# A change to a kernel

A Trainium2 kernel in raw Bass. Each change is traced through the code before it is run; then its result is given, and at the end why.

## The inputs

From the reference program:

~~~python
kernel_name = 'mk_adj_resnorm_d1_adj_r2_cad4e9'
_drawn_inputs = setup_inputs
def setup_inputs(seed: int=0):
    np.random.seed(seed)
    _w = jnp.asarray
    def _rec_inputs():
        import jax
        import jax.numpy as jnp
        _gk = jax.random.key(seed)
        x = -0.0002928 + 1 * jax.random.normal(jax.random.fold_in(_gk, 1), (4096, 256), jnp.float32)
        _a = jax.random.bernoulli(jax.random.fold_in(_gk, 2), 0.000488281, (4096, 4096))
        _af = _a.astype(jnp.float32)
        adj = _af
        return (x, adj)
    x, adj = _rec_inputs()
    def _L0_gnn_setup():
        import jax, jax.numpy as jnp
        import numpy as np
        SIZE_U = 2048
        SIZE_V = 2048
        N = SIZE_U + SIZE_V
        C_IN = 256
        C_OUT = 256
        EDGE_P = 0.005
        LEAKY_SLOPE = 0.01
        def _xavier_uniform(key, shape):
            fan_in, fan_out = shape
            lim = float(np.sqrt(6.0 / (fan_in + fan_out)))
            return jax.random.uniform(key, shape, jnp.float32, minval=-lim, maxval=lim)
        key = jax.random.key(seed)
        k1, k2, k3, k4 = jax.random.split(key, 4)
        x = jax.random.normal(k1, (N, C_IN), jnp.float32)
        adj = (jax.random.uniform(k2, (N, N)) < EDGE_P).astype(jnp.float32)
        weightr = _xavier_uniform(k3, (C_IN, C_OUT))
        weightd = _xavier_uniform(k4, (C_IN, C_OUT))
        bias = jnp.zeros((C_OUT,), jnp.float32)
        return {'x': x, 'adj': adj, 'weightr': weightr, 'weightd': weightd, 'bias': bias}
    _L0_gnn_all = _L0_gnn_setup()
    _L0_gnn_in = {k: v for k, v in _L0_gnn_all.items() if k in ('weightr', 'weightd', 'bias')}
    del _L0_gnn_all
    return {'x': x, 'adj': adj, 'L0_gnn_weightr': _L0_gnn_in['weightr'], 'L0_gnn_weightd': _L0_gnn_in['weightd'], 'L0_gnn_bias': _L0_gnn_in['bias']}
def setup_inputs(seed=0):
    import zlib
    import numpy as np
    out = dict(_drawn_inputs(seed))
    spreads = {'L0_gnn_bias': (0.0, 0.1)}
    factors = {}
    for name, (base, spread) in spreads.items():
        noise = np.random.default_rng([zlib.crc32(name.encode()), seed]).standard_normal(out[name].shape)
        drawn = base * np.exp(spread * noise) if base else spread * noise
        out[name] = jnp.asarray(drawn.astype(out[name].dtype))
    for name, factor in factors.items():
        out[name] = (out[name] * factor).astype(out[name].dtype)
    return out
~~~

## The kernel

This version passes the check below. Parts that the changes do not touch are left out, as marked.

~~~python
import concourse.bass as bass
from concourse import mybir
from contextlib import ExitStack
N = 4096
C = 256
P = 128
TILES = N // P
HALF = TILES // 2
KC = C // P
GROUP = 4
GROUPS = TILES // GROUP
SLOPE = 0.01
EPS = 1e-5
WIDTHS = (1280, 1408, 1408)
NS = len(WIDTHS)
STARTS = tuple(sum(WIDTHS[:s]) for s in range(NS))
K = 8
KS = K + 1
PAY = K + 2
ROW = N + NS * K
BATCH = 4
BATCHES = TILES // BATCH
BP = BATCH * NS
RAW = 3
CAP = 4
LIST_LAG = 6
# ... lines 27 to 38 stand in the diff
    todo = {R: [0, 1] for R in range(0, TILES, 2)}
    order, visits = [], []
    for t in range(TILES):
        now, seen = [], []
        for R, left in todo.items():
            near = [s for s in left if t >= max(table_at[s], lists_at[R])]
            if near == [0] and lists_at[R] >= table_at[1]:
                near = []
            if near and len(now) + 2 * len(near) <= CAP:
                now += [(R + v, s) for v in range(2) for s in near]
                seen += [(R + v, tuple(near)) for v in range(2)]
                todo[R] = [s for s in left if s not in near]
        order.append(now)
        visits.append(seen)
    full = [R + v for R, left in todo.items() if left for v in range(2)]
    rest = [R for R in range(TILES) if R not in full]
    ends = rest + full
    first = [(R, s) for R in full for s in todo[R // 2 * 2]]
    late = first[:2] + [(R, NS - 1) for R in rest] + first[2:] + [(R, NS - 1) for R in full]
    lasts = {R: (*todo[R // 2 * 2], NS - 1) for R in ends}
    return order, late, visits, ends, lasts
def sparse_path(nc, ctx, x, adj, wr, wd, bias, out, flag):
    f32 = mybir.dt.float32
    f16 = mybir.dt.float16
    bf16 = mybir.dt.bfloat16
    u32 = mybir.dt.uint32
    ALU = mybir.AluOpType
    ACT = mybir.ActivationFunctionType
    AX = mybir.AxisListType
    def sb(name, shape, dt=f32):
        return ctx.enter_context(nc.sbuf_tensor("s_" + name, shape, dt))
    def sem(name):
        return ctx.enter_context(nc.semaphore("s_" + name))
    GATHERS, LATE, VISITS, ENDS, LASTS = make_plan()
    N_EARLY = sum(map(len, VISITS))
    def visits_of(t):
        return VISITS[t] if 0 <= t < TILES else []
    stage_segs = [visit for now in VISITS for visit in now] + [(R, LASTS[R]) for R in ENDS]
    earlier = [max((m for m in range(k) if stage_segs[m][0] == R), default=-1) for k, (R, _) in enumerate(stage_segs)]
    stage_of = {(R, s): k for k, (R, segs) in enumerate(stage_segs) for s in segs}
    ringed = [g for now in GATHERS + [LATE] for g in now]
    place = {g: n for n, g in enumerate(ringed)}
    built = [(R, s) for R, segs in stage_segs for s in segs]
# ... lines 82 to 87 stand in the diff
    acc = sb("acc", [P, TILES, C])
    ring = sb("ring", [P, RING, C])
    spread = sb("spread", [P, S_RING, P])
    junk = sb("junk", [P, ROW], bf16)
    x_early = sb("x_early", [P, 2, BATCH, C])
    x_cols = sb("x_cols", [P, 2, 2 * KC, P])
    weights = sb("weights", [P, 2, KC, C])
    bias_rows = sb("bias_rows", [P, C])
    ident = sb("ident", [P, P])
    ones = sb("ones", [P, P])
    before = sb("before", [P, P], f16)
    minus_next = sb("minus_next", [P, P], f16)
    lane_cells = sb("lane_cells", [P, P, BP], f16)
# ... lines 101 to 107 stand in the diff
    valid = sb("valid", [P, BP, K], f16)
    pay = sb("pay", [P, BP, PAY + 1], f16)
    steps = sb("steps", [P, BP, PAY + 1], f16)
    reach = sb("reach", [P, P, BP], f16)
    mask = sb("mask", [P, BP, KS])
    kk = sb("kk", [P, BP])
    count = sb("count", [P, TILES * NS], f16)
    start = sb("start", [P, TILES * NS], f16)
# ... lines 116 to 121 stand in the diff
    marks = sb("marks", [P, 4])
    stats = sb("stats", [P, Z_PAIRS, 24])
# ... lines 124 to 129 stand in the diff
    starts_ps = list_bank[:, 0:BP]
    steps_cols = list_bank[:, 64:64 + BP * (PAY + 1)]
    lane_cols = list_bank[:, 256:256 + BP * (PAY + 1)].rearrange("p (b k) -> p b k", k=PAY + 1)
    raw_ld = [[sem(f"raw_ld{b}{s}") for s in range(NS)] for b in range(RAW)]
# ... lines 134 to 143 stand in the diff
    reach_ok, steps_ok, lane_ps, lane_ok = sem("reach_ok"), sem("steps_ok"), sem("lane_ps"), sem("lane_ok")
    ring_ld = [sem(f"ring_ld{k}") for k in range(RING)]
    spread_ok, y_ps, acc_ok, u_ok = sem("spread_ok"), sem("y_ps"), sem("acc_ok"), sem("u_ok")
    root_ok, diag_ok = sem("root_ok"), sem("diag_ok")
    var_ok, rstd_ok, shift_ok, y_ok = sem("var_ok"), sem("rstd_ok"), sem("shift_ok"), sem("y_ok")
    stored = [sem(f"stored{k}") for k in range(Z_PAIRS)]
# ... lines 150 to 156 stand in the diff
        return raw[:, b, first * C:(first + m) * C]
    def y_pair(k):
        return y_banks[(N_EARLY + 2 * k) % Y_BUFS // 2][:, :]
    def y_ps_of(k):
        return y_banks[k % Y_BUFS // 2][:, k % 2 * C:(k % 2 + 1) * C]
    def stat(k, n, m=1):
        return stats[:, k % Z_PAIRS, n:n + m]
    def stat_group(q, n, m):
        ks = GROUPS_END[q]
        first = ks[0] % Z_PAIRS
        return stats[:, first:first + len(ks), n:n + m]
    def z_pair(k, v=0, m=2):
        first = (2 * (k % Z_PAIRS) + v) * C
        return raw[:, 1, first:first + m * C]
    def seg_cols(t, s, more=0):
        first = STARTS[s] + s * K
        return raw[:, t % RAW, first:first + WIDTHS[s] + more]
    def rows_of(R, s):
        n = place[R, s]
        return ring[:, n % RING, :], ring_ld[n % RING], 16 * (n // RING + 1)
    def cells_of(j):
        return slice(j * BP, (j + 1) * BP)
# ... lines 179 to 185 stand in the diff
            def load_x(g):
                sp.dma_start(x_early[:, g % 2], x_v[:, g * BATCH:(g + 1) * BATCH, :]).then_inc(x_ld[g % 2], 16)
            def load_w(s, w):
                sp.dma_start(weights[:, s], w.rearrange("(k p) n -> p k n", p=P)).then_inc(w_ld[s], 16)
            load_x(0)
            for t in range(TILES):
                if t >= RAW:
                    sp.wait_ge(sum_ok, t - RAW + 1)
                    sp.wait_ge(find_ok, t - RAW + 1)
                for s in range(NS):
                    sp.dma_start(seg_cols(t, s), adj[t * P:(t + 1) * P, STARTS[s]:STARTS[s] + WIDTHS[s]]).then_inc(
                        raw_ld[t % RAW][s], 16)
                if t == 0:
                    load_w(0, wr)
                if t == 2:
                    load_w(1, wd)
                    sp.wait_ge(consts, N_CONSTS)
                    for s in range(NS):
                        sp.dma_start(tables[s][WIDTHS[s]:WIDTHS[s] + 1, :], zeros[:, :]).then_inc(zero_st, 16)
                    sp.dma_start(bias_rows[:, :], bias.partition_broadcast(P)).then_inc(bias_ld, 16)
                g = t // BATCH + 1
                if t % BATCH == 0 and g < BATCHES:
# ... lines 208 to 229 stand in the diff
        def _(act):
            def turn_out(m):
                act.wait_ge(xT_ps, m + 1)
                if m >= 2:
                    act.wait_ge(h_ps, m - 1)
                nc.scalar.copy(x_cols[:, m % 2].rearrange("p k r -> p (k r)"), xT_bank[:, :]).then_inc(xT_ok, 1)
            def scale_rows(m):
                act.wait_ge(pow_ok, m + 1)
                act.wait_ge(h_ps, m + 1)
                for v in range(2):
                    t = 2 * m + v
                    nc.scalar.activation(acc[:, t, :], h_banks[m % 2][:, v * C:(v + 1) * C], ACT.Copy,
                                         scale=dinv[:, t:t + 1]).then_inc(g_ok, 1)
            def store_rows(m):
                act.wait_ge(g_ok, 2 * m + 2)
                for t in (2 * m, 2 * m + 1):
                    act.dma_start(table_rows(t), acc[:, t, :]).then_inc(row_st[m], 16)
# ... lines 247 to 253 stand in the diff
                        act.wait_ge(sum_ok, t)
                    nc.scalar.activation(junk[:, :], raw[:, t % RAW, :], ACT.Abs,
                                         accum_out=sums[:, t:t + 1]).then_inc(sum_ok, 1)
                m = t // 2
                if t % 2 == 0 and 1 <= m <= TILES // 2:
                    scale_rows(m - 1)
                if t % 2 == 1 and m + 1 < TILES // 2:
                    turn_out(m + 1)
                if t % 2 == 0 and 1 <= m <= TILES // 2:
                    store_rows(m - 1)
                for R, _ in visits_of(t - 3):
                    act.wait_ge(y_ps, stage // 2 * 2 + 2)
                    act.wait_ge(row_st[R // 2], 32)
# ... lines 267 to 273 stand in the diff
                    act.wait_ge(stored[k % Z_PAIRS], 16 * (k // Z_PAIRS))
                nc.scalar.copy(z_pair(k), y_pair(k)).then_inc(u_ok, 1)
            def normal(k):
                act.wait_ge(shift_ok, group_of[k] + 1)
                for v in range(2):
# ... lines 279 to 289 stand in the diff
                g = 2 * m // BATCH
                pe.wait_ge(x_ld[g % 2], 16 * (g // 2 + 1))
                if m >= 1:
                    pe.wait_ge(xT_ok, m)
                for v in range(2):
                    for k in range(KC):
                        i = nc.tensor.transpose(xT_bank[:, (v * KC + k) * P:(v * KC + k + 1) * P],
                                                x_early[:, g % 2, 2 * m % BATCH + v, k * P:(k + 1) * P], ident[:, :])
                i.then_inc(xT_ps, 1)
            def make_rows(m):
                side = m // (HALF // 2)
                pe.wait_ge(w_ld[side], 16)
                pe.wait_ge(xT_ok, m + 1)
                if m >= 2:
                    pe.wait_ge(g_ok, 2 * m - 2)
                for v in range(2):
                    for k in range(KC):
                        i = nc.tensor.matmul(h_banks[m % 2][:, v * C:(v + 1) * C], x_cols[:, m % 2, v * KC + k, :],
                                             weights[:, side, k, :], start=(k == 0), stop=(k == KC - 1))
                i.then_inc(h_ps, 1)
            def starts_batch(j):
                pe.wait_ge(count_ok, j + 1)
                if j >= 1:
                    pe.wait_ge(lane_ok, j)
                nc.tensor.matmul(starts_ps, before[:, :], count[:, cells_of(j)],
                                 start=True, stop=True).then_inc(start_ps, 1)
            def steps_batch(j):
                pe.wait_ge(pay_ok, j + 1)
                nc.tensor.matmul(steps_cols, minus_next[:, :], pay[:, :, :].rearrange("p b k -> p (b k)"),
                                 start=True, stop=True).then_inc(steps_ps, 1)
            def lanes_batch(j):
                pe.wait_ge(reach_ok, j + 1)
                pe.wait_ge(steps_ok, j + 1)
                for b in range(BP):
                    i = nc.tensor.matmul(lane_cols[:, b, :], reach[:, :, b], steps[:, b, :], start=True, stop=True)
                i.then_inc(lane_ps, 1)
            def add_rows(k):
                R, segs = stage_segs[k]
                if k >= Y_BUFS and k % 2 == 0:
                    if k - Y_BUFS < N_EARLY:
                        pe.wait_ge(acc_ok, k - Y_BUFS + 2)
                    else:
                        pe.wait_ge(u_ok, (k - Y_BUFS - N_EARLY) // 2 + 1)
                if k == 0:
                    pe.wait_ge(bias_ld, 16)
                if earlier[k] >= 0:
                    pe.wait_ge(acc_ok, earlier[k] + 1)
                else:
# ... lines 338 to 344 stand in the diff
                for s in segs:
                    rows, landed, value = rows_of(R, s)
                    pe.wait_ge(landed, value)
                    i = nc.tensor.matmul(y_ps_of(k), spread[:, built_at[R, s] % S_RING, :], rows,
                                         start=False, stop=s == segs[-1], skip_group_check=True)
                i.then_inc(y_ps, 1)
            pe.wait_ge(consts, N_CONSTS)
            turn_x(0)
            stage = 0
            for t in range(TILES + AFTER):
                j = t // BATCH - 1
                if t % BATCH == 1 and 0 <= j < BATCHES:
                    lanes_batch(j)
                if t % 2 == 0 and t < TILES:
                    make_rows(t // 2)
                if t % BATCH == 0 and 0 <= j < BATCHES:
                    starts_batch(j)
                if t % 2 == 0 and t + 2 < TILES:
                    turn_x(t // 2 + 1)
                if t % BATCH == 0 and 0 <= j < BATCHES:
                    steps_batch(j)
                for _ in visits_of(t - 2):
                    add_rows(stage)
# ... lines 368 to 370 left out
            while stage < len(stage_segs):
                add_rows(stage)
                stage += 1
        @block.gpsimd
        def _(pool):
            nc.gpsimd.memset(ident[:, :], 0.0).then_inc(consts, 1)
            nc.gpsimd.memset(before[:, :], 1.0).then_inc(consts, 1)
            nc.gpsimd.memset(minus_next[:, :], 0.0).then_inc(consts, 1)
            for s in range(NS):
                first = STARTS[s] + s * K + WIDTHS[s]
                i = nc.gpsimd.memset(raw[:, :, first:first + K], 1.0)
# ... lines 382 to 389 left out
            nc.gpsimd.memset(half_neg[:, :], -0.5).then_inc(consts, 1)
            pool.wait_ge(consts, 9)
            nc.gpsimd.affine_select(out=ident[:, :], in_=ident[:, :], compare_op=ALU.not_equal, fill=1.0, base=0,
# ... lines 393 to 403 left out
            tables_seen = 0
            def gather(R, s):
                nonlocal lists_seen, tables_seen
                if R // BATCH + 1 > lists_seen:
                    lists_seen = R // BATCH + 1
                    pool.wait_ge(lane_ok, lists_seen)
                if tables_seen == 0:
                    pool.wait_ge(zero_st, 16 * NS)
                pairs = (STARTS[s] + WIDTHS[s] + P) // (2 * P)
                for m in range(tables_seen, pairs):
                    pool.wait_ge(row_st[m], 32)
                tables_seen = max(tables_seen, pairs)
                rows, landed, _ = rows_of(R, s)
                if place[R, s] >= RING:
                    pool.wait_ge(y_ps, stage_of[ringed[place[R, s] - RING]] + 1)
                nc.gpsimd.indirect_dma_start(
                    rows, None, tables[s],
                    bass.IndirectOffsetOnAxis(ap=lane_idx[:, R * NS + s:R * NS + s + 1], axis=0)).then_inc(landed, 16)
            def make_diag(k):
                n = first_no[k]
                R = stage_segs[k][0]
                pool.wait_ge(root_ok, R // 2 + 1)
                if n >= DIAGS:
# ... lines 427 to 452 stand in the diff
                nc.gpsimd.tensor_tensor(stat_group(q, 18, 2), stat_group(q, 16, 2),
                                        half_neg[:, 0:2 * m].rearrange("p (k v) -> p k v", v=2),
# ... lines 455 to 466 stand in the diff
                finish(ended)
                ended += 1
        @block.vector
        def _(dve):
            links = [0]
            def then(i):
                links[0] += 1
                i.then_inc(link, 1)
                dve.wait_ge(link, links[0])
            nc.vector.memset(ones[:, :], 1.0)
            for s in range(NS):
                nc.vector.memset(widths[:, :, s], float(WIDTHS[s]))
                i = nc.vector.memset(pay[:, s::NS, K:K + 1], float(WIDTHS[s]))
            then(i)
            dve.wait_ge(consts, N_CONSTS)
            then(nc.vector.tensor_scalar(pay[:, :, K + 2], own_lane[:, :].broadcast_to([P, BP]), 1.0, None, ALU.mult))
            def find(t, s):
                dve.wait_ge(raw_ld[t % RAW][s], 16 * (t // RAW + 1))
                return nc.vector.max_index(found[:, t // BATCH % 2, t % BATCH, s, :], ones[:, 0:K], seg_cols(t, s, K))
            def count_batch(j):
                if j >= 1:
                    dve.wait_ge(steps_ps, j)
                    dve.wait_ge(start_ps, j)
                cells = found[:, j % 2].rearrange("p b s k -> p (b s) k")
                limit = widths[:, :, :].rearrange("p b s -> p (b s)").unsqueeze(2).broadcast_to([P, BP, K])
                nc.vector.tensor_tensor(valid[:, :, :], cells, limit, ALU.is_lt)
                then(nc.vector.tensor_tensor(pay[:, :, 0:K], cells, limit, ALU.min))
                with nc.allow_low_precision("counts up to 8"):
                    nc.vector.tensor_reduce(count[:, cells_of(j)], valid[:, :, :], AX.X, ALU.add).then_inc(count_ok, 1)
            def starts_of(j):
                dve.wait_ge(start_ps, j + 1)
                then(nc.vector.tensor_copy(start[:, cells_of(j)], starts_ps))
                nc.vector.tensor_scalar(pay[:, :, K + 1], start[:, cells_of(j)], -1.0, None, ALU.mult).then_inc(pay_ok, 1)
# ... lines 500 to 508 left out
            def lanes_of(j):
                dve.wait_ge(lane_ps, j + 1)
                nc.vector.tensor_copy(lane_row[:, cells_of(j)], lane_cols[:, :, K + 2])
                then(nc.vector.tensor_scalar(kk[:, :], lane_cols[:, :, K + 1], own_lane[:, :], float(K),
                                             ALU.add, ALU.min))
                then(nc.vector.tensor_tensor(mask[:, :, :], slots[:, :].unsqueeze(1).broadcast_to([P, BP, KS]),
                                             kk[:, :].unsqueeze(2).broadcast_to([P, BP, KS]), ALU.is_equal))
                then(nc.vector.tensor_tensor(mask[:, :, :], mask[:, :, :], lane_cols[:, :, 0:KS], ALU.mult))
                with nc.allow_low_precision("whole numbers up to 1408"):
                    nc.vector.tensor_reduce(lane_idx[:, cells_of(j)], mask[:, :, :], AX.X, ALU.add).then_inc(lane_ok, 1)
            n_built = 0
            def build(k):
                nonlocal n_built
                R, segs = stage_segs[k]
                dve.wait_ge(lane_ok, R // BATCH + 1)
                for s in segs:
                    if n_built >= S_RING:
                        dve.wait_ge(y_ps, stage_of[built[n_built - S_RING]] + 1)
                    nc.vector.tensor_scalar(spread[:, n_built % S_RING, :], lanes32[:, :],
                                            lane_row[:, R * NS + s:R * NS + s + 1], None,
                                            ALU.is_equal).then_inc(spread_ok, 1)
                    n_built += 1
            stage = 0
            for t in range(TILES + 1):
                j = t // BATCH - 1
                for s in range(NS):
                    if t < TILES:
                        i = find(t, s)
                        if s == NS - 1:
                            i.then_inc(find_ok, 1)
                    if t % BATCH == 0 and 0 <= j < BATCHES and s == 0:
                        starts_of(j)
                        reach_of(j)
                    if t % BATCH == 0 and 0 <= j < BATCHES and s == 1:
                        steps_of(j)
                    if t % BATCH == 1 and 0 <= j < BATCHES and s == 1:
                        lanes_of(j)
                for _ in visits_of(t - 1):
                    build(stage)
                    stage += 1
                if t % BATCH == BATCH - 1:
                    dve.wait_ge(find_ok, t + 1)
                    count_batch(t // BATCH)
            dve.wait_ge(count_ok, BATCHES)
# ... lines 553 to 560 stand in the diff
            then(nc.vector.tensor_tensor(checks[:, :], start[:, :], count[:, :], ALU.add))
            then(nc.vector.tensor_reduce(marks[:, 1:2], checks[:, :], AX.X, ALU.max))
            then(nc.vector.tensor_scalar(marks[:, 1:2], marks[:, 1:2], float(P), None, ALU.is_gt))
            then(nc.vector.tensor_scalar(marks[:, 0:1], marks[:, 0:1], 1.0, None, ALU.is_lt))
            dve.wait_ge(lane_ok, BATCHES)
            nc.vector.tensor_tensor(marks[:, 2:3], marks[:, 0:1], marks[:, 1:2], ALU.max).then_inc(bad_ok, 1)
# ... lines 567 to 583 stand in the diff
                                                       z_pair(k, v, 1), ALU.mult, ALU.add)
                then(i)
# ... lines 586 to 591 stand in the diff
            def means(q, which):
                return stat_group(q, 12, 4).rearrange("p k (v t) -> p k v t", t=2)[:, :, :, which]
            def shift(q):
# ... lines 595 to 619 stand in the diff
    f32 = mybir.dt.float32
    ALU = mybir.AluOpType
    ACT = mybir.ActivationFunctionType
    AX = mybir.AxisListType
    def sb(name, shape):
        return ctx.enter_context(nc.sbuf_tensor("g_" + name, shape, f32))
    def pb(name, shape):
        return ctx.enter_context(nc.psum_tensor("g_" + name, shape, f32))
    def sem(name):
        return ctx.enter_context(nc.semaphore("g_" + name))
    adj_rows = [sb(f"adj_rows{u}", [P, N]) for u in range(2)]
    x_rows = [sb(f"x_rows{u}", [P, C]) for u in range(2)]
    x_cols = [sb(f"x_cols{u}", [P, KC * P]) for u in range(2)]
    adj_cols = [sb(f"adj_cols{u}", [P, GROUP * P]) for u in range(2)]
    weights = sb("weights", [P, 2, KC, C])
    feats = sb("feats", [P, TILES, C])
    bias_rows = sb("bias_rows", [P, C])
    ident = sb("ident", [P, P])
    deg = sb("deg", [P, 4])
    dinv = sb("dinv", [P, TILES])
    minus_half = sb("minus_half", [P, 1])
    z = sb("z", [P, 4, C])
    stats = sb("stats", [P, 16])
    y = [sb(f"y{u}", [P, C]) for u in range(2)]
    cols_ps = [pb(f"cols_ps{u}", [P, GROUP * P]) for u in range(2)]
    prod_ps = [pb(f"prod_ps{u}", [P, C]) for u in range(2)]
    const_ld = sem("const_ld")
    ident_ok = sem("ident_ok")
    a_ld = [sem(f"a_ld{u}") for u in range(2)]
    a_xT_ps = sem("a_xT_ps")
    a_xT = sem("a_xT")
    a_prod = sem("a_prod")
    a_deg = sem("a_deg")
    a_pow = sem("a_pow")
    a_feat = sem("a_feat")
    dve_step = sem("dve_step")
    b_ld = [sem(f"b_ld{u}") for u in range(2)]
    b_T_ps = sem("b_T_ps")
    b_T = sem("b_T")
    b_prod = sem("b_prod")
    b_read = sem("b_read")
    b_var = sem("b_var")
    b_rstd = sem("b_rstd")
    b_y = sem("b_y")
    b_st = [sem(f"b_st{u}") for u in range(2)]
    LINKS_A = 3
    LINKS_B = 6
    with nc.Block() as block:
        @block.sync
        def _(sp):
            for s, w in enumerate((wr, wd)):
                sp.dma_start(weights[:, s], w.rearrange("(k p) n -> p k n", p=P)).then_inc(const_ld, 16)
            sp.dma_start(bias_rows[:, :], bias.partition_broadcast(P)).then_inc(const_ld, 16)
            def load(rows, ld):
                for u, r in enumerate(rows):
                    sp.dma_start(x_rows[u][:, :], x[bass.ds(r * P, P), :]).then_inc(ld[u], 16)
                    sp.dma_start(adj_rows[u][:, :], adj[bass.ds(r * P, P), :]).then_inc(ld[u], 16)
            load((0, 1), a_ld)
            with sp.Fori(1, TILES // 2) as pair:
                i = pair * 2
                sp.wait_ge(a_feat, i)
                load((i, i + 1), a_ld)
            sp.wait_ge(a_feat, TILES)
            load((0, 1), b_ld)
            with sp.Fori(1, TILES // 2) as pair:
                i = pair * 2
                sp.wait_ge(b_read, i)
                load((i, i + 1), b_ld)
        @block.scalar
        def _(act):
# ... lines 690 to 700 left out
        @block.tensor
        def _(pe):
            pe.wait_ge(ident_ok, 3)
            pe.wait_ge(const_ld, 48)
            for s in range(2):
                with pe.Fori(s * HALF // 2, (s + 1) * HALF // 2) as pair:
                    i = pair * 2
                    for u in range(2):
                        pe.wait_ge(a_ld[u], i * 16 + 32)
                        for k in range(KC):
                            t = nc.tensor.transpose(cols_ps[u][:, k * P:(k + 1) * P],
                                                    x_rows[u][:, k * P:(k + 1) * P], ident[:, :])
# ... lines 713 to 719 left out
            def transposes(u, g):
                for j in range(GROUP):
                    c = g * GROUP + j
                    t = nc.tensor.transpose(cols_ps[g % 2][:, j * P:(j + 1) * P],
                                            adj_rows[u][:, c * P:(c + 1) * P], ident[:, :])
# ... lines 725 to 739 left out
        @block.gpsimd
        def _(pool):
            nc.gpsimd.memset(minus_half[:, :], -0.5).then_inc(ident_ok, 1)
            nc.gpsimd.memset(ident[:, :], 0.0).then_inc(ident_ok, 1)
            pool.wait_ge(ident_ok, 2)
            nc.gpsimd.affine_select(out=ident[:, :], in_=ident[:, :], compare_op=ALU.not_equal, fill=1.0, base=0,
                                    pattern=[[-1, P]], channel_multiplier=1).then_inc(ident_ok, 1)
            with pool.Fori(0, TILES // 2) as pair:
                i = pair * 2
                for u in range(2):
                    pool.wait_ge(a_deg, i + u + 1)
                    nc.gpsimd.tensor_tensor(deg[:, 2:3], deg[:, 1:2], minus_half[:, :], ALU.pow).then_inc(a_pow, 1)
            with pool.Fori(0, TILES // 2) as pair:
                i = pair * 2
                for u in range(2):
                    pool.wait_ge(b_var, i + u + 1)
                    nc.gpsimd.tensor_tensor(stats[:, 13:14], stats[:, 12:13], minus_half[:, :],
                                            ALU.pow).then_inc(b_rstd, 1)
# ... lines 758 to 761 left out
        @block.vector
        def _(dve):
            with dve.Fori(0, TILES // 2) as pair:
                i = pair * 2
                for u in range(2):
# ... lines 767 to 773 left out
                    link(nc.vector.reduce_sum(deg[:, 0:1], adj_rows[u][:, :], axis=AX.X))
                    nc.vector.tensor_scalar(deg[:, 1:2], deg[:, 0:1], 1.0, 1e-38, ALU.add, ALU.max).then_inc(a_deg, 1)
                    link(nc.vector.tensor_scalar(deg[:, 3:4], deg[:, 0:1], 1.0, 0.0, ALU.add, ALU.is_gt))
                    dve.wait_ge(a_pow, t + 1)
                    link(nc.vector.tensor_tensor(dinv[:, bass.ds(t, 1)], deg[:, 2:3], deg[:, 3:4], ALU.mult))
                    dve.wait_ge(a_prod, t + 1)
                    nc.vector.tensor_scalar(feats[:, bass.ds(t, 1), :], prod_ps[u][:, :], dinv[:, bass.ds(t, 1)],
                                            None, ALU.mult).then_inc(a_feat, 1)
            dve.wait_ge(const_ld, 48)
            with dve.Fori(0, TILES // 2) as pair:
                i = pair * 2
                for u in range(2):
# ... lines 786 to 792 left out
                    link(nc.vector.tensor_tensor(z[:, 0, :], prod_ps[u][:, :], feats[:, bass.ds(t, 1), :], ALU.add))
                    link(nc.vector.scalar_tensor_tensor(z[:, 1, :], z[:, 0, :], dinv[:, bass.ds(t, 1)],
                                                        bias_rows[:, :], ALU.mult, ALU.add))
                    link(nc.vector.scalar_tensor_tensor(z[:, 2, :], z[:, 1, :], SLOPE, z[:, 1, :], ALU.mult, ALU.max))
                    dve.wait_ge(b_ld[u], i * 16 + 32)
                    nc.vector.tensor_tensor(z[:, 3, :], z[:, 2, :], x_rows[u][:, :], ALU.add).then_inc(b_read, 1)
                    dve.wait_ge(b_read, t + 1)
                    link(nc.vector.bn_stats(stats[:, 0:6], z[:, 3, :]))
                    nc.vector.tensor_tensor(stats[:, 6:8], stats[:, 1:3], stats[:, 4:6], ALU.add)
                    link(nc.vector.tensor_tensor(stats[:, 8:9], stats[:, 1:2], stats[:, 4:5], ALU.subtract))
                    nc.vector.tensor_scalar(stats[:, 9:10], stats[:, 6:7], 0.5, None, ALU.mult)
                    nc.vector.tensor_scalar(stats[:, 11:12], stats[:, 7:8], 1.0 / C, EPS, ALU.mult, ALU.add)
                    link(nc.vector.tensor_tensor(stats[:, 10:11], stats[:, 8:9], stats[:, 8:9], ALU.mult))
                    nc.vector.scalar_tensor_tensor(stats[:, 12:13], stats[:, 10:11], 0.25, stats[:, 11:12],
                                                   ALU.mult, ALU.add).then_inc(b_var, 1)
                    dve.wait_ge(b_rstd, t + 1)
                    nc.vector.tensor_scalar(y[u][:, :], z[:, 3, :], stats[:, 9:10], stats[:, 13:14],
                                            ALU.subtract, ALU.mult).then_inc(b_y, 1)
# ... lines 811 to 819 left out
def kernel(**inputs):
# ... lines 821 to 826 left out
    for name in _INS:
        a = _np.ascontiguousarray(inputs[name])
        arrays[f"in_{name}_dram"] = a
        args.append(nc.dram_tensor(f"in_{name}_dram", a.shape, _mybir.dt.from_np(a.dtype), kind="ExternalInput").ap())
    args.append(nc.dram_tensor("out_0_dram", (N, C), _mybir.dt.float32, kind="ExternalOutput").ap())
# ... lines 832 to 834 left out
~~~

## The check

Each version is built for the chip and then run in the instruction-level simulator with its race detector on. The run must end, and the outputs must be finite and agree with the reference within bounds. A version can fail by a data race, a semaphore race, a deadlock, NaN or inf, wrong values, a read of memory that it has not written, or a refusal by the build. The simulator fills memory that was never written with NaN and refuses most reads of bytes that still belong to an earlier tile.

## Change 1, to the kernel above

~~~diff
--- before.py
+++ after.py
@@ -27,12 +27,14 @@
 TABLE_LAG = 3
 RING = 40
 S_RING = 20
-DIAGS = 4
+DIAGS = 8
+DIAG_AHEAD = 2
 Y_BUFS = 8
 AFTER = 3
 Z_PAIRS = 8
-U_AHEAD = 5
-S_AHEAD = 8
+U_AHEAD = 2
+S_AHEAD = 12
+X_AHEAD = 8
 def make_plan():
     lists_at = [BATCH * (R // BATCH) + LIST_LAG for R in range(TILES)]
     table_at = [(STARTS[s] + WIDTHS[s]) // P + TABLE_LAG - 1 for s in range(NS)]
@@ -82,6 +84,10 @@
     built_at = {g: n for n, g in enumerate(built)}
     firsts = [k for k, m in enumerate(earlier) if m < 0]
     first_no = {k: n for n, k in enumerate(firsts)}
+    EARLY_DIAGS = sum(k < N_EARLY for k in firsts)
+    stages_at = [0]
+    for now in VISITS:
+        stages_at.append(stages_at[-1] + len(now))
     built_upto = [max(built_at[R, s] for s in segs) + 1 for R, segs in stage_segs]
     tables = [nc.dram_tensor(f"rows{s}", [WIDTHS[s] + 1, C], f32, kind="Internal").ap() for s in range(NS)]
     raw = sb("raw", [P, RAW, ROW])
@@ -101,7 +107,7 @@
     lanes32 = sb("lanes32", [P, P])
     slots = sb("slots", [P, KS])
     own_lane = sb("own_lane", [P, 1])
-    half_neg = sb("half_neg", [P, 4])
+    half_neg = sb("half_neg", [P, 8])
     zeros = sb("zeros", [1, C])
     widths = sb("widths", [P, BATCH, NS])
     found = sb("found", [P, 2, BATCH, NS, K], u32)
@@ -116,6 +122,7 @@
     lane_row = sb("lane_row", [P, TILES * NS])
     lane_idx = sb("lane_idx", [P, TILES * NS], u32)
     sums = sb("sums", [P, TILES])
+    parts = sb("parts", [P, NS + 1])
     deg = sb("deg", [P, TILES])
     dinv = sb("dinv", [P, TILES])
     checks = sb("checks", [P, TILES * NS])
@@ -124,6 +131,7 @@
     root = sb("root", [P, TILES])
     diag = sb("diag", [P, DIAGS, P])
     HALF_X = TILES // 2
+    assert ENDS == list(range(TILES))
     xT_bank, h_even, h_odd, list_bank, *y_banks = [
         ctx.enter_context(nc.psum_tensor(f"s_bank{k}", [P, 512], f32)) for k in range(8)]
     h_banks = (h_even, h_odd)
@@ -134,10 +142,11 @@
     x_ld = [sem(f"x_ld{g}") for g in range(2)]
     w_ld = [sem(f"w_ld{k}") for k in range(2)]
     bias_ld, zero_st = sem("bias_ld"), sem("zero_st")
-    xl_ld = [sem(f"xl_ld{k}") for k in range(2)]
+    xl_ld = [sem(f"xl_ld{k}") for k in range(X_AHEAD)]
     row_st = [sem(f"row_st{t}") for t in range(TILES // 2)]
     consts = sem("consts")
     sum_ok, find_ok = sem("sum_ok"), sem("find_ok")
+    parts_ok, two_ok, end_diag = sem("parts_ok"), sem("two_ok"), sem("end_diag")
     deg_ok, pow_ok = sem("deg_ok"), sem("pow_ok")
     xT_ps, xT_ok, h_ps, g_ok = sem("xT_ps"), sem("xT_ok"), sem("h_ps"), sem("g_ok")
     count_ok, start_ps, pay_ok, steps_ps = sem("count_ok"), sem("start_ps"), sem("pay_ok"), sem("steps_ps")
@@ -150,7 +159,7 @@
     link, bad_ok, bad_ps, flag_ok = sem("link"), sem("bad_ok"), sem("bad_ps"), sem("flag_ok")
     N_CONSTS = 14
     PAIRS = TILES // 2
-    GROUPS_END = [(2 * q, 2 * q + 1) for q in range(TILES // 4 - 1)] + [(TILES // 2 - 2,), (TILES // 2 - 1,)]
+    GROUPS_END = [(0, 1, 2, 3), (4, 5, 6, 7), (8, 9, 10, 11), (12, 13), (14,), (15,)]
     group_of = {k: q for q, ks in enumerate(GROUPS_END) for k in ks}
     def x_late(n, m=2):
         b, first = (2, n) if n < HALF_X else (0, n - HALF_X)
@@ -179,7 +188,7 @@
     def table_rows(t):
         s = max(s for s in range(NS) if STARTS[s] <= t * P)
         return tables[s][t * P - STARTS[s]:(t + 1) * P - STARTS[s], :]
-    with nc.Block() as block:
+    with nc.Block(no_gpsimd_drain=True) as block:
         @block.sync
         def _(sp):
             x_v = x.rearrange("(t p) n -> p t n", p=P)
@@ -208,22 +217,23 @@
                     if g >= 2:
                         sp.wait_ge(xT_ps, BATCH // 2 * (g - 1))
                     load_x(g)
-            for part in range(2):
-                sp.wait_ge(sum_ok, TILES - 2 + part)
-                sp.wait_ge(find_ok, TILES - 2 + part)
-                n = part * HALF_X
-                while n < (part + 1) * HALF_X:
-                    m = 1
-                    while n + m < (part + 1) * HALF_X and ENDS[n + m] == ENDS[n] + m:
-                        m += 1
-                    sp.dma_start(x_late(n, m).rearrange("p (t n) -> p t n", n=C),
-                                 x_v[:, ENDS[n]:ENDS[n] + m, :]).then_inc(xl_ld[part], 16)
-                    n += m
+            def load_late(k):
+                sp.dma_start(x_late(2 * k).rearrange("p (t n) -> p t n", n=C),
+                             x_v[:, 2 * k:2 * k + 2, :]).then_inc(xl_ld[k % X_AHEAD], 16)
+            sp.wait_ge(parts_ok, NS)
+            sp.wait_ge(find_ok, TILES)
+            sp.wait_ge(row_st[PAIRS - 1], 32)
+            for k in range(X_AHEAD):
+                if k == X_AHEAD // 2:
+                    sp.wait_ge(y_ps, N_EARLY + 2)
+                load_late(k)
             out_v = out.rearrange("(m v p) n -> m p v n", v=2, p=P)
             for k in range(TILES // 2):
                 sp.wait_ge(y_ok, k + 1)
                 sp.dma_start(out_v[ENDS[2 * k] // 2],
                              z_pair(k).rearrange("p (v n) -> p v n", v=2)).then_inc(stored[k % Z_PAIRS], 16)
+                if k + X_AHEAD < PAIRS:
+                    load_late(k + X_AHEAD)
             for k in range(Z_PAIRS):
                 sp.wait_ge(stored[k], 16 * PAIRS // Z_PAIRS)
         @block.scalar
@@ -247,7 +257,15 @@
             turn_out(0)
             stage = 0
             for t in range(TILES + AFTER):
-                if t < TILES:
+                if t == TILES - 1:
+                    act.wait_ge(sum_ok, t)
+                    for s in range(NS):
+                        act.wait_ge(raw_ld[t % RAW][s], 16 * (t // RAW + 1))
+                        first = STARTS[s] + s * K
+                        i = nc.scalar.activation(junk[:, first:first + WIDTHS[s] + K], seg_cols(t, s, K), ACT.Abs,
+                                                 accum_out=parts[:, s:s + 1]).then_inc(parts_ok, 1)
+                    act.wait_ge(parts_ok, NS)
+                elif t < TILES:
                     for s in range(NS):
                         act.wait_ge(raw_ld[t % RAW][s], 16 * (t // RAW + 1))
                     if t >= 1:
@@ -267,7 +285,6 @@
                     nc.scalar.copy(acc[:, R, :], y_ps_of(stage)).then_inc(acc_ok, 1)
                     stage += 1
             act.wait_ge(find_ok, TILES)
-            act.wait_ge(sum_ok, TILES)
             def sums_out(k):
                 act.wait_ge(y_ps, N_EARLY + 2 * k + 2)
                 if k >= Z_PAIRS:
@@ -279,11 +296,15 @@
                     i = nc.scalar.activation(z_pair(k, v, 1), z_pair(k, v, 1),
                                              ACT.Identity, bias=stat(k, 20 + v), scale=stat(k, 18 + v))
                 i.then_inc(y_ok, 1)
-            for k in range(PAIRS + U_AHEAD):
-                if k < PAIRS:
-                    sums_out(k)
-                if k >= U_AHEAD:
-                    normal(k - U_AHEAD)
+            turned = 0
+            for k in range(PAIRS):
+                sums_out(k)
+                for _ in range(2):
+                    if GROUPS_END[group_of[turned]][-1] <= k - U_AHEAD:
+                        normal(turned)
+                        turned += 1
+            for k in range(turned, PAIRS):
+                normal(k)
         @block.tensor
         def _(pe):
             def turn_x(m):
@@ -338,7 +359,10 @@
                     pe.wait_ge(g_ok, R + 1)
                 nc.tensor.matmul(y_ps_of(k), ident[:, :], acc[:, R, :], start=True, stop=False, skip_group_check=True)
                 if k in first_no:
-                    pe.wait_ge(diag_ok, first_no[k] + 1)
+                    if k < N_EARLY:
+                        pe.wait_ge(diag_ok, first_no[k] + 1)
+                    else:
+                        pe.wait_ge(end_diag, first_no[k] - EARLY_DIAGS + 1)
                     nc.tensor.matmul(y_ps_of(k), diag[:, first_no[k] % DIAGS, :], bias_rows[:, :],
                                      start=False, stop=False, skip_group_check=True)
                 pe.wait_ge(spread_ok, built_upto[k])
@@ -427,26 +451,37 @@
                     pool.wait_ge(y_ps, firsts[n - DIAGS] + 1)
                 nc.gpsimd.tensor_scalar(diag[:, n % DIAGS, :], ident[:, :], root[:, R:R + 1], None,
                                         ALU.mult).then_inc(diag_ok, 1)
-            seen = 0
+            def degrees(m):
+                both = slice(2 * m, 2 * m + 2)
+                if m < PAIRS - 1:
+                    pool.wait_ge(sum_ok, 2 * m + 2)
+                    nc.gpsimd.tensor_scalar(deg[:, both], sums[:, both], 1.0 - NS * K, None, ALU.add).then_inc(deg_ok, 1)
+                else:
+                    pool.wait_ge(sum_ok, 2 * m + 1)
+                    nc.gpsimd.tensor_scalar(deg[:, 2 * m:2 * m + 1], sums[:, 2 * m:2 * m + 1], 1.0 - NS * K, None, ALU.add)
+                    pool.wait_ge(parts_ok, NS - 1)
+                    nc.gpsimd.tensor_tensor(parts[:, NS:NS + 1], parts[:, 0:1], parts[:, 1:2], ALU.add).then_inc(two_ok, 1)
+                    pool.wait_ge(two_ok, 1)
+                    pool.wait_ge(parts_ok, NS)
+                    nc.gpsimd.tensor_scalar(deg[:, 2 * m + 1:2 * m + 2], parts[:, NS - 1:NS], parts[:, NS:NS + 1],
+                                            1.0 - NS * K, ALU.add, ALU.add).then_inc(deg_ok, 1)
+                pool.wait_ge(deg_ok, m + 1)
+                nc.gpsimd.tensor_tensor(dinv[:, both], deg[:, both], half_neg[:, 0:2], ALU.pow).then_inc(pow_ok, 1)
+            def roots(m):
+                both = slice(2 * m, 2 * m + 2)
+                pool.wait_ge(pow_ok, m + 1)
+                nc.gpsimd.tensor_tensor(root[:, both], deg[:, both], dinv[:, both], ALU.mult).then_inc(root_ok, 1)
             for t in range(TILES):
                 if t % 2 == 1:
-                    m = t // 2
-                    both = slice(2 * m, 2 * m + 2)
-                    pool.wait_ge(sum_ok, t + 1)
-                    nc.gpsimd.tensor_scalar(deg[:, both], sums[:, both], 1.0 - NS * K, None, ALU.add).then_inc(deg_ok, 1)
-                    pool.wait_ge(deg_ok, m + 1)
-                    nc.gpsimd.tensor_tensor(dinv[:, both], deg[:, both], half_neg[:, 0:2], ALU.pow).then_inc(pow_ok, 1)
+                    degrees(t // 2)
                 for R, s in GATHERS[t]:
                     gather(R, s)
-                if t % 2 == 1:
-                    m = t // 2
-                    both = slice(2 * m, 2 * m + 2)
-                    pool.wait_ge(pow_ok, m + 1)
-                    nc.gpsimd.tensor_tensor(root[:, both], deg[:, both], dinv[:, both], ALU.mult).then_inc(root_ok, 1)
-                for _ in VISITS[t]:
-                    if seen in first_no:
-                        make_diag(seen)
-                    seen += 1
+                if t % 2 == 1 and t < TILES - 1:
+                    roots(t // 2)
+                if t + DIAG_AHEAD < TILES:
+                    for k in range(stages_at[t + DIAG_AHEAD], stages_at[t + DIAG_AHEAD + 1]):
+                        if k in first_no:
+                            make_diag(k)
             def finish(q):
                 m = len(GROUPS_END[q])
                 pool.wait_ge(var_ok, q + 1)
@@ -455,12 +490,11 @@
                                         ALU.pow).then_inc(rstd_ok, 1)
             ended = 0
             end_at = {R: max(n for n, g in enumerate(LATE) if g[0] == R) for R in ENDS}
-            tail_firsts = [k for k in firsts if k >= N_EARLY]
             for n, (R, s) in enumerate(LATE):
                 gather(R, s)
-                if n >= 24 and tail_firsts:
-                    make_diag(tail_firsts.pop(0))
-                while ended < len(GROUPS_END) and end_at[ENDS[2 * GROUPS_END[ended][-1] + 1]] <= n - 10:
+                if n == 1:
+                    roots(PAIRS - 1)
+                while ended < len(GROUPS_END) and end_at[ENDS[2 * GROUPS_END[ended][-1] + 1]] <= n - 12:
                     finish(ended)
                     ended += 1
             while ended < len(GROUPS_END):
@@ -553,8 +587,8 @@
             with nc.allow_low_precision("counts"):
                 then(nc.vector.tensor_reduce(checks[:, 0:TILES], count[:, :].rearrange("p (t s) -> p t s", s=NS), AX.X,
                                              ALU.add))
-            dve.wait_ge(sum_ok, TILES)
-            then(nc.vector.scalar_tensor_tensor(checks[:, 0:TILES], checks[:, 0:TILES], float(NS * K), sums[:, :],
+            dve.wait_ge(deg_ok, PAIRS)
+            then(nc.vector.scalar_tensor_tensor(checks[:, 0:TILES], checks[:, 0:TILES], 1.0, deg[:, :],
                                                 ALU.add, ALU.is_equal))
             then(nc.vector.tensor_reduce(marks[:, 0:1], checks[:, 0:TILES], AX.X, ALU.min))
             lanes_of(BATCHES - 1)
@@ -567,17 +601,16 @@
             for k in range(S_AHEAD):
                 build(N_EARLY + k)
             dve.wait_ge(root_ok, PAIRS)
-            X_PARTS = []
-            for part in range(2):
-                runs = [n for n in range(part * HALF_X, (part + 1) * HALF_X)
-                        if n == part * HALF_X or ENDS[n] != ENDS[n - 1] + 1]
-                X_PARTS.append(len(runs))
+            for k in firsts[EARLY_DIAGS:]:
+                n, R = first_no[k], stage_segs[k][0]
+                dve.wait_ge(y_ps, firsts[n - DIAGS] + 1)
+                nc.vector.tensor_scalar(diag[:, n % DIAGS, :], ident[:, :], root[:, R:R + 1], None,
+                                        ALU.mult).then_inc(end_diag, 1)
             def ending(k):
                 zk = z_pair(k)
                 dve.wait_ge(u_ok, k + 1)
                 then(nc.vector.scalar_tensor_tensor(zk, zk, SLOPE, zk, ALU.mult, ALU.max))
-                part = 2 * k // HALF_X
-                dve.wait_ge(xl_ld[part], 16 * X_PARTS[part])
+                dve.wait_ge(xl_ld[k % X_AHEAD], 16 * (k // X_AHEAD + 1))
                 for v in range(2):
                     R = ENDS[2 * k + v]
                     i = nc.vector.scalar_tensor_tensor(z_pair(k, v, 1), x_late(2 * k + v, 1), root[:, R:R + 1],
@@ -586,6 +619,8 @@
                 for v in range(2):
                     i = nc.vector.bn_stats(stat(k, 6 * v, 6), z_pair(k, v, 1))
                 then(i)
+                if k and k == GROUPS_END[group_of[k]][0]:
+                    shift(group_of[k] - 1)
                 for v in range(2):
                     i = nc.vector.bn_aggr(stat(k, 12 + 2 * v, 2), stat(k, 6 * v, 6))
                 then(i)
@@ -595,25 +630,19 @@
                 dve.wait_ge(rstd_ok, q + 1)
                 nc.vector.scalar_tensor_tensor(stat_group(q, 20, 2), means(q, 0), -1.0, stat_group(q, 18, 2),
                                                ALU.mult, ALU.mult).then_inc(shift_ok, 1)
-            shifted = 0
-            for k in range(TILES // 2):
+            for k in range(PAIRS):
                 for v in range(2):
                     if 2 * k + S_AHEAD + v < TILES:
                         build(N_EARLY + 2 * k + S_AHEAD + v)
                 ending(k)
                 q = group_of[k]
-                while shifted < q:
-                    shift(shifted)
-                    shifted += 1
                 if k == GROUPS_END[q][-1]:
                     first, m = GROUPS_END[q][0], len(GROUPS_END[q])
                     nc.vector.scalar_tensor_tensor(
                         stat_group(q, 16, 2),
                         deg[:, 2 * first:2 * (first + m)].rearrange("p (k v) -> p k v", v=2), EPS, means(q, 1),
                         ALU.mult, ALU.add).then_inc(var_ok, 1)
-            while shifted < len(GROUPS_END):
-                shift(shifted)
-                shifted += 1
+            shift(len(GROUPS_END) - 1)
             dve.wait_ge(bad_ps, 1)
             nc.vector.tensor_scalar(flag[:, :], list_bank[:, 0:1], 0.0, None, ALU.is_gt).then_inc(flag_ok, 1)
 def dense_path(nc, ctx, x, adj, wr, wd, bias, out):
~~~

### Trace

**1. The diff, hunk by hunk.**
- Constants: `DIAGS` 4→8, `DIAG_AHEAD`=2, `U_AHEAD` 5→2, `S_AHEAD` 8→12, `X_AHEAD`=8.
- Plan tables: `EARLY_DIAGS`, `stages_at`. Buffers: `half_neg` to 8 columns, new `parts` [P,4], larger `diag`. `ENDS` is asserted.
- Semaphores: eight `xl_ld`, plus `parts_ok`, `two_ok`, `end_diag`. `GROUPS_END` has groups of up to four pairs. The Block takes `no_gpsimd_drain`.
- SP: one late x load per pair into `raw` buffers 2 and 0.
- Act: tile 31 is summed in three parts, the `sum_ok` TILES wait is gone, and the normal order is new.
- PE: the last diags wait on `end_diag`.
- Pool: `degrees`, `roots`, diags two tiles ahead, later `finish`.
- DVE: the check uses `deg`, DVE writes four diags, and `shift` moves inside `ending`.

**2. The plan by hand.** `table_at` is 12, 23, 34, and `lists_at` is 6, 10, 14, 18, 22, 26, 30, 34 per four rows. Visits with segment 0: t=12 R0–3, 13 R4–7, 14 R8–11, 18 R12–15, 22 R16–19. Segment 1 for those rows comes at t=23–27. Both segments: t=28 R20–21, 29 R22–23, 30 R24–25, 31 R26–27. R28–31 remain. So `ENDS` is 0..31 and the assert holds. `N_EARLY`=20+20+8=48. `firsts` is 0–19, 40–47, 76–79, and `EARLY_DIAGS`=28.

**3. Space and count.** In bytes: `raw` 49440, `acc` 32768, `ring` 40960, `spread` 10240, `junk` 8240, `x_early` 8192, `x_cols` and `weights` 8192, `diag` 4096, and about 15 KB for the rest. That makes some 177 KB against about 208 KiB. Nine more semaphores bring this path to roughly 120, below the 256 on the core, of which some are reserved.

**4. Does tile 31's sum stay ordered?** Act waits `sum_ok` 31, which covers the earlier writes of `junk`. `raw_ld[1][s]` at 16*11=176 matches the eleven loads t=1,4,…,31. The parts read `seg_cols(t, s, K)`, so together they contain 24 ones. Pool waits `parts_ok` 2 and adds columns 0 and 1 into column 3, waits `two_ok`, waits `parts_ok` 3, then computes column 2 + column 3 − 23. `sums[:, 31]` is never written; the printed reader takes `sums[:, 30]` only. The old DVE reader of all `sums` now reads `deg` after `deg_ok` 16.

**5. Is `deg[:, 30]` covered, having no increment?** A later Pool instruction over the same partitions raises `deg_ok`. The Trainium skill's GPSIMD page says a Pool core starts the next instruction after its share of the last, and completion needs all eight cores. So completion of the later one implies the earlier one is complete, and no partition crosses cores. The check `count+1 == deg` equals the old `count+24 == sums`.

**6. Can diags made early deadlock Pool?** At t=10 and 11, n=0–7 need no slot wait. At t=12, n=8–11 wait `y_ps` 1–4. Those stages' gathers were issued earlier in the same trip. PE trip 14 needs `g_ok` 12, hence `pow_ok` 6, raised at Pool trip 11; its turns need act trip 13, behind trip 12's `scale_rows` wait, which is already met.
At t=16 the wait is `y_ps` 8 (visit 13), and at t=20 it is 12 (visit 14). At t=26–29 the waits reach only 20 (visit 22). No waited stage follows a second visit that needs Pool's next degree. Root: for visit 14, R≤11 needs `root_ok` 6, given by `roots(5)` at t=11. Every wait is met.

**7. Is the wait chain at the seam closed?** `degrees(15)` at Pool t=31 needs act only. DVE then passes `deg_ok` 16 and runs `lanes_of(7)`, fed by PE trip 33, whose earlier stages 44–45 had their diags at Pool t=28 and gathers at t=30. Gather (28,0) waits `lane_ok` 8, and after (28,1) Pool runs `roots(15)`. DVE builds stages 48–59 before `root_ok` 16. The last, n_built=67, looks back to entry 47, stage 43, so `y_ps` 44, which PE reaches without roots 15. The elided lines after PE's loop may hold the flag matmul; if it waits `bad_ok`, DVE raises that before these builds, from its printed waits.

**8. DVE diags.** n=28–31 use slots 4–7, last used by n=20–23, stages 40–43. The waits are `y_ps` 41–44, so PE has read them and Pool's writes precede through `diag_ok`. PE's waits are `end_diag` 1–4 for stages 76–79. Pool makes just n<28, so no slot has two unordered writers.

**9. Late x loads.** Pairs 0–7 go to `raw[2]`, which held tile 29; pairs 8–15 go to `raw[0]`, which held tile 30. `parts_ok` 3 implies act had waited `sum_ok` 31, and `find_ok` 32 covers DVE. A pair uses its semaphore at 16 or 32. Load k+8 follows `y_ok` k+1, hence `ending(k)`'s wait for 16, so no increment is mixed. Tile 31's buffer `raw[1]` is overwritten by `z_pair`; act waited its own `parts_ok` 3 and `find_ok` 32, which replaces the removed wait.

**10. Does act's new order cycle with DVE?** After `sums_out(5)` come normals 0,1; after 6: 2,3; after 9: 4,5; after 10: 6,7; after 13: 8,9; after 14: 10,11; after 15: 12,13. `sums_out(8)` needs `stored[0]` 16, from normal 0; `sums_out(12)` needs normal 4, done.
Normal 0 needs `shift(0)`, in `ending(4)`, which needs `u_ok` 5. `shift(1)` is in `ending(8)` at `u_ok` 9, before normal 4. `shift(2)` is in `ending(12)`, `shift(3)` in `ending(14)`, `shift(4)` in `ending(15)`, and the last follows the loop. `ending(8)` needs load 8, after `y_ok` 1; `ending(15)` needs `y_ok` 8, normal 7. All are earlier.

**11. Can Pool's `finish` starve gathers?** Group 0 ends at R7, LATE index 9, so `finish(0)` comes at n=21 and needs `u_ok` 4, whose gathers are out. `finish(1)` comes at n=29 (R15, index 17). `finish(2)` comes at n=37 (R23, index 25) and needs `ending(11)`, with builds 76–79 waiting `y_ps` up to 68 (entry 75, stage 67). That needs R19's gather at index 21 and `u_ok` 6. The rest follow the loop. Ring reuse reaches only entry 55, an early stage. Nothing cycles.

**12. Stats.** Groups occupy slots 0–3, 4–7, 0–3, 4–5, 6, 7, all contiguous. Four pairs need eight `half_neg` columns, now present. Slot 0 is rewritten in `ending(8)` after `u_ok` 9, which followed `stored[0]` and thus normal 0's reads. Group 2's later columns come after `u_ok` 12, which implies `stored[3]`. `shift` reads means closed by an earlier `then(i)`, and Pool's column 18 through `rstd_ok`.

**13. The missing drain.** Every Pool gather is waited for by PE through `ring_ld`, and the last Pool arithmetic by DVE through `rstd_ok`, so the work that a drain would protect is consumed within the block. How the builder takes the keyword is not printed.

**14. Weighing.** No fault was found. The riskiest new access is DVE's write of `diag` slots 4–7, closed by `dve.wait_ge(y_ps, firsts[n - DIAGS] + 1)`. The residual risk lies in the Block keyword and elided lines. The forecast is a pass.

Verdict before the run: it passes the check (chance of passing: 88 in 100).

### Result

The version passed the check. It also gave the right result on a Trainium2 chip.

## Why change 1 passed

A near version deadlocked:

~~~text
DeadlockException: Deadlock detected!
simulate(): machine quiescent with 22 timeline(s) still parked — deadlock:
  core 0 I-1617: parked on SemWait { wait: SyncWait { sync_type: semaphore, id: 199, ant_name: Some("s_spread_ok"), wait_mode: sem_ge_imm, wait_value: Some(71), wait_reg: None }, receive_overhead_ns: 12 }
  core 0 I-2237: parked on SemWait { wait: SyncWait { sync_type: semaphore, id: 205, ant_name: Some("s_var_ok"), wait_mode: sem_ge_imm, wait_value: Some(1), wait_reg: None }, receive_overhead_ns: 35 }
[cut]
~~~

From that version to this one:

~~~diff
--- before.py
+++ after.py
@@ -221,5 +221,5 @@
                 sp.dma_start(x_late(2 * k).rearrange("p (t n) -> p t n", n=C),
                              x_v[:, 2 * k:2 * k + 2, :]).then_inc(xl_ld[k % X_AHEAD], 16)
-            sp.wait_ge(sum_ok, TILES)
+            sp.wait_ge(parts_ok, NS)
             sp.wait_ge(find_ok, TILES)
             sp.wait_ge(row_st[PAIRS - 1], 32)
~~~

The easiest place to break is the late x load. Tile 31 is no longer summed in one activation. Act takes it in three parts, each with `.then_inc(parts_ok, 1)`, so `sum_ok` stops at 31. Every remaining wait must ask for no more than that. This version's SP asks `sp.wait_ge(parts_ok, NS)`, which is reachable. It also orders the loads after tiles 29 and 30, since act waits `sum_ok` at 31 before the parts.

The near version kept `sp.wait_ge(sum_ok, TILES)`, a wait for 32. SP never issued `load_late(0)`, so `ending(0)` in DVE could not pass its wait on `xl_ld[0]`. The printed values fit. The early stages hold 56 spreads, `S_AHEAD` adds 12, and the builds before `ending(0)` add 2, which gives 70. PE's stage 62 needs 71, the parked `s_spread_ok` wait. Group 0 never ends, so Pool's `finish(0)` stays at `s_var_ok` 1. The SP line is not in the uncut part of the message, but the differing line and these counts make it the cause. The deciding rule comes from the code: a wait's value must not exceed the increments that remain.

The trace in hindsight. The forecast was right. Step 9 decided it: it read the SP waits as `parts_ok` 3 and `find_ok` 32 and tied `parts_ok` to act's wait at `sum_ok` 31. Step 4 supplied the split of tile 31. Neither says outright that a wait for `sum_ok` 32 would hang, though step 4 says the remaining DVE reader moved to `deg`. Step 7 left the flag matmul to elided lines, and step 13 left the `no_gpsimd_drain` keyword open. The build and the simulator run settle that the keyword is accepted and that no deadlock arises. The right result on the chip shows that its run ended correctly as well.

To carry over. When one iteration of a producer moves to a new semaphore, recount the final value of the old one and check every remaining wait on it, on all engines, against that total. Then check that the replacement wait still covers the earlier iterations whose buffers are reused.
